# A change to a kernel

A Trainium2 kernel in raw Bass. Each change is traced through the code before it is run; then its result is given, and at the end why.

## The inputs

From the reference program:

~~~python
kernel_name = 'mk_adj_preln_d2_adj_r2_fa68f9'
~~~

The reference program's inputs, by name, type and shape:

~~~text
x: float32 [16, 512, 256]
adj: float32 [512, 512]
L0_gnn_w_qkv: float32 [256, 768]
L0_gnn_w_proj: float32 [256, 256]
L0_gnn_b_proj: float32 [256]
L0_gnn_ln_gamma: float32 [256]
L0_gnn_ln_beta: float32 [256]
L1_gnn_Wq: float32 [256, 256]
L1_gnn_bq: float32 [256]
L1_gnn_Wk: float32 [256, 256]
L1_gnn_bk: float32 [256]
L1_gnn_Wv: float32 [256, 256]
L1_gnn_bv: float32 [256]
L1_gnn_Wo: float32 [256, 256]
L1_gnn_bo: float32 [256]
~~~

## The kernel

This version passes the check below. Parts that the changes do not touch are left out, as marked.

~~~python
import concourse.bass as bass
from concourse import mybir
from contextlib import ExitStack
F32, F16, BF16 = mybir.dt.float32, mybir.dt.float16, mybir.dt.bfloat16
ALU, ACT = mybir.AluOpType, mybir.ActivationFunctionType
PARTS = 128
BATCH, TOKENS, DIM, HEADS = 16, 512, 256, 8
HEAD = DIM // HEADS
UNITS = 2 * BATCH
TILES = TOKENS // PARTS
HALVES = DIM // PARTS
SLOTS, QUARTERS = HEADS, TILES
PAIRS = HEADS // 2
QK_TILES = 4
STACK = 3 * HEAD
W_SCALE = 256.0
ROOT = float(HEAD) ** 0.5
MASKED = -1.0e9 * ROOT
EPS = 1e-5
CONSTS = 16 * 9
QK_BANK = (1, 0, 0, 0)
LAID = 2
STACK_DMAS = 6 * 16
def twice(row):
    return row[:, :].unsqueeze(1).to_broadcast([PARTS, 2, DIM])
class Step:
    def __init__(self, c, i=None, layers=None):
        self.c, self.i, self.layers = c, i, layers
    def has(self, d):
        return self.i is not None or 0 <= self.c + d < UNITS
    def layer(self, d):
        return self.layers if self.i is not None else (self.c + d) // BATCH
    def parity(self, d):
        return (self.c + d) % 2
    def count(self, per_unit, d, extra=0):
        least = per_unit * (self.c + d) + extra
        return least if self.i is None else self.i * (2 * per_unit) + least
    def next(self):
        return Step(self.c + 1, self.i, self.layers)
    def unit(self, d):
        return self.c + d if self.i is None else self.i * 2 + (self.c + d)
def need(engine, semaphore, value):
    if not isinstance(value, int) or value > 0:
        engine.wait_ge(semaphore, value)
def run_steps(engine, step, change=14):
    for t in range(-3, 2):
        step(Step(t))
    with engine.Fori(1, change // 2) as i:
        step(Step(0, i, 0))
        step(Step(1, i, 0))
    for t in range(change, 18):
        step(Step(t))
    with engine.Fori(9, 14) as i:
        step(Step(0, i, 1))
        step(Step(1, i, 1))
    for t in range(28, UNITS + 1):
        step(Step(t))
def build(nc, x, adj, w_qkv0, w_out0, b_out0, gamma, beta, w_qkv1, b_q1, b_k1, b_v1, w_out1, b_out1, out):
    x1 = nc.dram_tensor("x1", [BATCH, TOKENS, DIM], F32).ap()
    w_qkv, w_out = (w_qkv0, w_qkv1), (w_out0, w_out1)
    def tokens(a, b):
        return a.rearrange("b (t p) d -> p b t d", p=PARTS)[:, bass.ds(b, 1), :, :].rearrange("p b t d -> p (b t) d")
    with ExitStack() as ctx:
        def sb(name, shape, dt):
            return ctx.enter_context(nc.sbuf_tensor(name, shape, dt))
        def ps(name):
            return ctx.enter_context(nc.psum_tensor(name, [PARTS, 512], F32))
        def sem(name):
            return ctx.enter_context(nc.semaphore(name))
        ident_f = sb("ident_f", [PARTS, PARTS], F32)
        ident_b = sb("ident_b", [PARTS, PARTS], BF16)
        ident_h = sb("ident_h", [PARTS, PARTS], F16)
        ones = sb("ones", [PARTS, HEAD], F32)
        eps = sb("eps", [PARTS, TILES], F32)
        minus_half = sb("minus_half", [PARTS, TILES], F32)
        mask_q = sb("mask_q", [PARTS, TILES, TOKENS], BF16)
        mask_k = sb("mask_k", [PARTS, TILES, TOKENS], BF16)
        w_hi = [sb(f"w_hi{n}", [PARTS, HALVES, 3 * DIM], F16) for n in range(2)]
        w_lo = [sb(f"w_lo{n}", [PARTS, HALVES, 3 * DIM], F16) for n in range(2)]
        w_o = [sb(f"w_o{n}", [PARTS, HALVES, DIM], F32) for n in range(2)]
        bias_o = [sb(f"bias_o{n}", [PARTS, DIM], F32) for n in range(2)]
        bias_v = sb("bias_v", [PARTS, DIM], F32)
# ... lines 83 to 94 left out
        h_lo = sb("h_lo", [PARTS, TILES, DIM], F16)
        ht_hi = [sb(f"ht_hi{n}", [PARTS, HALVES, TOKENS], F16) for n in range(2)]
        ht_lo = [sb(f"ht_lo{n}", [PARTS, HALVES, TOKENS], F16) for n in range(2)]
        qk_full = sb("qk_full", [PARTS, 2, TOKENS], F32)
        qk_hi = sb("qk_hi", [PARTS, QK_TILES, TOKENS], F16)
        qk_lo = sb("qk_lo", [PARTS, QK_TILES, TOKENS], F16)
        q_stack = [sb(f"q_stack{n}", [PARTS, HEADS, TOKENS], F16) for n in range(2)]
        k_stack = [sb(f"k_stack{n}", [PARTS, HEADS, TOKENS], F16) for n in range(2)]
        unused = sb("unused", [PARTS, 2, TOKENS], BF16)
        row_max = sb("row_max", [PARTS, HEADS, TILES], F32)
        neg_max = sb("neg_max", [4 * TILES, PARTS], F16)
        v = [sb(f"v{n}", [PARTS, TILES, DIM], F32) for n in range(2)]
        prob = sb("prob", [PARTS, HEADS, TILES, TOKENS], F32)
        half_sum = sb("half_sum", [PARTS, 2, TOKENS], F32)
        prob_sum = sb("prob_sum", [PARTS, HEADS, TOKENS], F32)
        heads_raw = sb("heads_raw", [PARTS, TOKENS], F32)
        recip = sb("recip", [PARTS, TOKENS], F32)
        heads_t = sb("heads_t", [PARTS, 2, TOKENS], F32)
        x_res = sb("x_res", [PARTS, TILES, DIM], F32)
        proj = sb("proj", [PARTS, TILES, DIM], F32)
        o_stats = sb("o_stats", [PARTS, TILES, 6], F32)
        o_moments = sb("o_moments", [PARTS, TILES, 2], F32)
        o_var = sb("o_var", [PARTS, TILES], F32)
        o_rstd = sb("o_rstd", [PARTS, TILES], F32)
        staging = prob[:, :, :, :].rearrange("p h k n -> p (h k n)")
        adj_in = staging[:, 0:TILES * TOKENS].rearrange("p (t n) -> p t n", t=TILES)
        W = HALVES * 3 * DIM
        w_in = [staging[:, 2048 + n * W:2048 + (n + 1) * W].rearrange("p (h n) -> p h n", h=HALVES)
# ... lines 123 to 125 left out
        pv = ps("pv")
        denom = ps("denom")
# ... lines 128 to 134 left out
        zeroed, pool_consts, mask_made, mask_turned = (
            sem("zeroed"), sem("pool_consts"), sem("mask_made"), sem("mask_turned"))
        w_high, setup_done = sem("w_high"), sem("setup_done")
        stats_done, moments_done, var_done, rstd_done, shift_done = (
            sem("stats_done"), sem("moments_done"), sem("var_done"), sem("rstd_done"), sem("shift_done"))
        h_done, h_hi_done, h_lo_done = sem("h_done"), sem("h_hi_done"), sem("h_lo_done")
        turned, ht_hi_done, ht_lo_done = sem("turned"), sem("ht_hi_done"), sem("ht_lo_done")
        qk_ready, qk_full_done, qk_hi_done, qk_lo_done = (
            sem("qk_ready"), sem("qk_full_done"), sem("qk_hi_done"), sem("qk_lo_done"))
        score_q_ready, max_done = sem("score_q_ready"), sem("max_done")
        max_turned, neg_max_done = sem("max_turned"), sem("neg_max_done")
        v_ready, v_done = sem("v_ready"), sem("v_done")
        banks_marked, mask_laid = sem("banks_marked"), sem("mask_laid")
        score_k_ready, prob_done = sem("score_k_ready"), sem("prob_done")
        half_done, sum_done = sem("half_done"), sem("sum_done")
        pv_done, denom_ready = sem("pv_done"), sem("denom_ready")
        raw_done, recip_done, heads_done = sem("raw_done"), sem("recip_done"), sem("heads_done")
        proj_ready, proj_done = sem("proj_ready"), sem("proj_done")
        res_biased, res_added = sem("res_biased"), sem("res_added")
        o_stats_done, o_moments_done, o_var_done, o_rstd_done = (
            sem("o_stats_done"), sem("o_moments_done"), sem("o_var_done"), sem("o_rstd_done"))
        scaled_done, result_done = sem("scaled_done"), sem("result_done")
        block = ctx.enter_context(nc.Block())
        @block.sync
        def _(sp):
            sp.dma_start(adj_in, adj.rearrange("(t p) n -> p t n", p=PARTS)).then_inc(adj_loaded, 16)
            for n in range(2):
                sp.dma_start(w_in[n], w_qkv[n].rearrange("(h p) n -> p h n", p=PARTS)).then_inc(w_loaded, 16)
            for n, b_out in enumerate((b_out0, b_out1)):
                sp.dma_start(w_o[n][:], w_out[n].rearrange("(h p) n -> p h n", p=PARTS)).then_inc(consts_loaded, 16)
                sp.dma_start(bias_o[n][:], b_out.partition_broadcast(PARTS)).then_inc(consts_loaded, 16)
            sp.dma_start(bias_v[:], b_v1.partition_broadcast(PARTS)).then_inc(consts_loaded, 16)
            sp.dma_start(gamma_b[:], gamma.partition_broadcast(PARTS)).then_inc(consts_loaded, 16)
            sp.dma_start(beta_b[:], beta.partition_broadcast(PARTS)).then_inc(consts_loaded, 16)
            for n, b in enumerate((b_q1, b_k1)):
                sp.dma_start(bias_qk[:, 2 * n:2 * n + 2], b).then_inc(consts_loaded, 16)
            def stack_pair(t, d, j):
                rows = slice(HEAD * j, HEAD * (j + 1))
                for n, part in enumerate((qk_hi, qk_lo, qk_hi)):
                    sp.dma_start(q_stack[t.parity(d)][HEAD * n:HEAD * (n + 1), 2 * j:2 * j + 2, :],
                                 part[rows, 0:2, :]).then_inc(pair_stacked[j], 16)
                for n, part in enumerate((qk_hi, qk_hi, qk_lo)):
                    sp.dma_start(k_stack[t.parity(d)][HEAD * n:HEAD * (n + 1), 2 * j:2 * j + 2, :],
                                 part[rows, 2:4, :]).then_inc(pair_stacked[j], 16)
            def place_max(t, d, g):
                dst = q_stack[t.parity(d)][STACK:STACK + 1, 4 * g:4 * g + 4, :]
                sp.dma_start(dst.rearrange("o h (t n) -> o (h t) n", n=PARTS),
                             neg_max[:, :]).then_inc(max_placed[g], 16)
            def load_residual(t):
                need(sp, stored, t.count(16, -1))
                b = t.unit(-1) - BATCH * t.layer(-1)
                src = x1 if t.layer(-1) else x
                sp.dma_start(x_res[:], tokens(src, b)).then_inc(res_loaded, 16)
            def store_result(t, d):
                need(sp, result_done, t.count(1, d + 1))
                b = t.unit(d) - BATCH * t.layer(d)
                dst = out if t.layer(d) else x1
                sp.dma_start(tokens(dst, b), x_res[:]).then_inc(stored, 16)
            def step(t):
                if t.has(3):
                    need(sp, h_done, t.count(1, 3))
                    src = x1 if t.layer(3) else x
                    b = t.unit(3) - BATCH * t.layer(3)
                    sp.dma_start(x_in[:], tokens(src, b)).then_inc(x_loaded, 16)
                if t.has(1):
                    need(sp, score_k_ready, t.count(32, 0))
                    stack_pair(t, 1, PAIRS - 1)
                if t.has(0):
                    need(sp, neg_max_done, t.count(2, 1))
                    place_max(t, 0, 1)
                if t.has(-1) and t.layer(-1) and t.layer(-2):
                    load_residual(t)
                if t.has(1):
                    need(sp, neg_max_done, t.count(2, 1, 1))
                    place_max(t, 1, 0)
                change = t.has(-1) and t.layer(-1) and t.layer(-2) == 0
                if change:
                    store_result(t, -2)
                    load_residual(t)
                if t.has(2):
                    need(sp, qk_lo_done, t.count(4, 3))
                    for j in range(PAIRS - 1):
                        if j == 2 and t.has(0):
                            need(sp, score_k_ready, t.count(32, 0, 24))
                        stack_pair(t, 2, j)
                if t.has(-2) and t.layer(-2) == 0 and not change:
                    store_result(t, -2)
                if t.has(-1) and t.layer(-1) == 0:
                    load_residual(t)
                if t.has(-1) and t.layer(-1):
                    store_result(t, -1)
            run_steps(sp, step, BATCH - 4)
            sp.wait_ge(stored, 16 * UNITS)
        @block.gpsimd
        def _(pool):
            for n, m in enumerate((ident_f, ident_b, ident_h)):
                pool.memset(m[:], 0.0).then_inc(zeroed, 1)
            pool.memset(ones[:], 1.0).then_inc(pool_consts, 1)
            pool.memset(minus_half[:], -0.5).then_inc(pool_consts, 1)
            pool.memset(eps[:], EPS).then_inc(pool_consts, 1)
            pool.wait_ge(zeroed, 3)
            for m in (ident_f, ident_b, ident_h):
                pool.affine_select(out=m[:], in_=m[:], compare_op=ALU.not_equal, fill=1.0, base=0,
                                   pattern=[[-1, PARTS]], channel_multiplier=1).then_inc(pool_consts, 1)
            pool.wait_ge(pool_consts, 6)
            pool.wait_ge(consts_loaded, CONSTS)
            def reciprocal_root(t, var_in, var_out, root, semaphores, value):
                pool.tensor_tensor(var_out[:], var_in, eps[:], ALU.add).then_inc(semaphores[0], 1)
                pool.wait_ge(semaphores[0], value)
                pool.tensor_tensor(root[:], var_out[:], minus_half[:], ALU.pow).then_inc(semaphores[1], 1)
            def sum_head(t, h):
                need(pool, prob_done, t.count(32, 0, 4 * h + 4))
                need(pool, sum_done, t.count(8, 0, h))
                pool.tensor_tensor(half_sum[:], prob[:, h, 0:2, :], prob[:, h, 2:4, :], ALU.add).then_inc(half_done, 1)
                pool.wait_ge(half_done, t.count(8, 0, h + 1))
                need(pool, denom_ready, t.count(2, -1, h // 4 + 1))
                pool.tensor_tensor(prob_sum[:, h, :], half_sum[:, 0, :], half_sum[:, 1, :], ALU.add).then_inc(sum_done, 1)
            def bias_residual(t, d):
                need(pool, res_loaded, t.count(16, d + 1))
                for k in range(2):
                    add = twice(bias_o[1] if t.layer(d) else beta_b)
                    pool.tensor_tensor(x_res[:, 2 * k:2 * k + 2, :], x_res[:, 2 * k:2 * k + 2, :], add,
                                       ALU.add).then_inc(res_biased, 1)
            def step(t):
                for s in range(SLOTS):
                    if s == 2 and t.has(-2) and t.layer(-2) == 0:
                        bias_residual(t, -2)
                        need(pool, proj_done, t.count(2, -1))
                        need(pool, res_biased, t.count(2, -1))
                        pool.tensor_tensor(x_res[:], x_res[:], proj[:], ALU.add).then_inc(res_added, 1)
                    if s == 3 and t.has(-2) and t.layer(-2) == 0:
                        need(pool, o_moments_done, t.count(4, -1))
                        need(pool, result_done, t.count(1, -2))
                        reciprocal_root(t, o_moments[:, :, 1], o_var, o_rstd, (o_var_done, o_rstd_done), t.count(1, -1))
                    if s == 6 and t.has(3):
                        need(pool, moments_done, t.count(4, 4))
                        need(pool, h_done, t.count(1, 3))
                        reciprocal_root(t, moments[:, :, 1], var_eps, rstd, (var_done, rstd_done), t.count(1, 4))
                    if s == 6 and t.has(-1) and t.layer(-1):
                        bias_residual(t, -1)
                    if t.has(0):
                        sum_head(t, s)
            run_steps(pool, step)
        @block.scalar
        def _(act):
            def h_of(t, k):
                if k == 0:
                    need(act, shift_done, t.count(1, 3))
                    need(act, h_lo_done, t.count(2, 2))
                for n in (2 * k, 2 * k + 1):
                    last = nc.scalar.activation(h_full[:, n, :], x_in[:, n, :], ACT.Relu,
                                                bias=shift[:, n:n + 1], scale=rstd[:, n:n + 1])
                if k == 1:
                    last.then_inc(h_done, 1)
            def h_high(t, k):
                act.wait_ge(h_done, t.count(1, 3))
                need(act, turned, t.count(2, 2))
                nc.scalar.activation(h_hi[:, 2 * k:2 * k + 2, :], h_full[:, 2 * k:2 * k + 2, :], ACT.Copy
                                     ).then_inc(h_hi_done, 1)
            def qk_of(t, m):
                need(act, qk_ready, t.count(4, 2, m + 1))
                need(act, qk_lo_done, t.count(4, 2, m - 1))
                bias = bias_qk[:, m:m + 1] if t.layer(2) else 0.0
                nc.scalar.activation(qk_full[:, m % 2, :], work[QK_BANK[m]][:], ACT.Identity, bias=bias,
                                     scale=1.0 / W_SCALE).then_inc(qk_full_done, 1)
                for j in range(PAIRS):
                    need(act, pair_stacked[j], t.count(STACK_DMAS, 2))
                nc.scalar.activation(qk_hi[:, m, :], work[QK_BANK[m]][:], ACT.Identity, bias=bias,
                                     scale=1.0 / W_SCALE).then_inc(qk_hi_done, 1)
            def lay_mask(t, n):
                s, q = divmod(n, QUARTERS)
                if q < LAID:
                    need(act, prob_done, t.count(32, 0, n - 1))
                    nc.scalar.activation(score_k[q % 2][:], mask_k[:, q, :], ACT.Copy).then_inc(mask_laid, 1)
            def step(t):
                for s in range(SLOTS):
                    for q in range(QUARTERS):
                        if s == 0 and q in (0, 1) and t.has(2):
                            h_of(t, q)
                        if s == 0 and q in (2, 3) and t.has(2):
                            h_high(t, q - 2)
                        if s == 2 and q == 1 and t.has(2):
                            need(act, turned, t.count(2, 3))
                            need(act, v_ready, t.count(2, 1) if t.has(0) else 0)
                            nc.scalar.activation(ht_lo[t.parity(2)][:].rearrange("p h n -> p (h n)"),
                                                 work[0][:].bitcast(F16), ACT.Copy).then_inc(ht_lo_done, 1)
                        if 3 <= s < 3 + QK_TILES and q == 0 and t.has(2):
                            qk_of(t, s - 3)
                        if t.has(0):
                            need(act, score_k_ready, t.count(32, 0, 4 * s + q + 1))
                            if q == 0:
                                need(act, pv_done, t.count(8, -1, 4 * (s // 4 + 1)))
                                need(act, half_done, t.count(8, -1, s + 1))
                            nc.scalar.activation(prob[:, s, q, :], score_k[q % 2][:], ACT.Exp,
                                                 scale=1.0 / ROOT).then_inc(prob_done, 1)
                        n = 4 * s + q + 2
                        if n < 32 and t.has(0):
                            lay_mask(t, n)
                        if n >= 32 and t.has(1):
                            lay_mask(t.next(), n - 32)
                        if q == 3 and ((s == 3 and t.has(-1)) or (s == 7 and t.has(0))):
                            done = t.count(2, 0) if s == 3 else t.count(2, 0, 1)
                            need(act, pv_done, t.count(8, 0) if s == 3 else t.count(8, 0, 4))
                            need(act, heads_done, done - 1)
                            nc.scalar.activation(heads_raw[:], pv[:], ACT.Copy).then_inc(raw_done, 1)
            act.wait_ge(setup_done, 6)
            act.wait_ge(banks_marked, 1)
            run_steps(act, step)
        @block.vector
        def _(dve):
            tiles_asked = dve.alloc_register("tiles_asked")
            dve.reg_mov(tiles_asked, 0)
            for n in range(2):
                nc.vector.memset(k_stack[n][STACK:STACK + 1, :, :], 1.0).then_inc(setup_done, 1)
            dve.wait_ge(adj_loaded, 16)
            nc.vector.tensor_scalar(mask_q[:], adj_in, 0.0, MASKED, ALU.is_equal, ALU.mult).then_inc(mask_made, 1)
            dve.wait_ge(w_loaded, 32)
            for n in range(2):
                nc.vector.tensor_scalar(w_hi[n][:], w_in[n], W_SCALE, None, ALU.mult).then_inc(w_high, 1)
                dve.wait_ge(w_high, n + 1)
                nc.vector.scalar_tensor_tensor(
                    w_lo[n][:].rearrange("p h n -> p (h n)"), w_in[n].rearrange("p h n -> p (h n)"), W_SCALE,
                    w_hi[n][:].rearrange("p h n -> p (h n)"), ALU.mult, ALU.subtract).then_inc(setup_done, 1)
            for n in range(2):
                dve.wait_ge(mask_turned, n + 1)
                nc.vector.tensor_copy(mask_k[:, 2 * n:2 * n + 2, :].rearrange("p t n -> p (t n)"),
                                      work[n][:].bitcast(BF16)).then_inc(setup_done, 1)
            dve.wait_ge(setup_done, 6)
            dve.wait_ge(consts_loaded, CONSTS)
            dve.wait_ge(pool_consts, 6)
            def tile_stats(t, source, st, semaphore, k):
                for n in (2 * k, 2 * k + 1):
                    nc.vector.bn_stats(st[:, n, :], source[:, n, :]).then_inc(semaphore, 1)
            def tile_moments(t, st, mom, semaphores, value):
                dve.wait_ge(semaphores[0], value)
                nc.vector.memset(flag[:], 0.0)
                for n in range(TILES):
                    nc.vector.bn_aggr(mom[:, n, :], st[:, n, :]).then_inc(semaphores[1], 1)
            def max_of(t, s, q):
                if q == 0 and s % 4 == 0:
                    need(dve, max_turned, t.count(2, 0, s // 4 + 1))
                dve.reg_add(tiles_asked, tiles_asked, 1)
                dve.wait_ge(setup_done, 6)
                dve.wait_ge(score_q_ready, tiles_asked)
                nc.vector.tensor_tensor_reduce(out=unused[:, q % 2, :], in0=score_q[q % 2][:], in1=mask_q[:, q, :],
                                               scale=1.0, scalar=-3.0e38, op0=ALU.add, op1=ALU.max,
                                               accum_out=row_max[:, s, q:q + 1]).then_inc(max_done, 1)
            def negate_max(t, d, g):
                need(dve, max_turned, t.count(2, d, g + 1))
                need(dve, max_placed[1 - g], t.count(16, d, 16 * g))
                nc.vector.tensor_scalar(neg_max[:], work[1 - g][0:4 * TILES, 0:PARTS], -1.0, None,
                                        ALU.mult).then_inc(neg_max_done, 1)
            def reciprocals(t, d, g, k):
                if k == 0:
                    need(dve, denom_ready, t.count(2, d, g + 1))
                    need(dve, heads_done, t.count(2, d, g))
                columns = slice(PARTS * k, PARTS * (k + 1))
                nc.vector.reciprocal(recip[:, columns], denom[:, columns]).then_inc(recip_done, 1)
            def normalise(t, d, g):
                need(dve, recip_done, t.count(8, d, 4 * (g + 1)))
                need(dve, raw_done, t.count(2, d, g + 1))
                need(dve, proj_ready, t.count(2, d))
                nc.vector.tensor_tensor(heads_t[:, g, :], heads_raw[:], recip[:], ALU.mult).then_inc(heads_done, 1)
            def take_v(t, k):
                need(dve, v_ready, t.count(2, 0, k + 1))
                need(dve, pv_done, t.count(8, -1))
                dst = v[t.parity(0)][:, 2 * k:2 * k + 2, :]
                bank = work[1 - k][:].rearrange("p (t n) -> p t n", t=2)
                if t.layer(0):
                    nc.vector.scalar_tensor_tensor(dst, bank, 1.0 / W_SCALE, twice(bias_v),
                                                   ALU.mult, ALU.add).then_inc(v_done, 1)
                else:
                    nc.vector.tensor_scalar(dst, bank, 1.0 / W_SCALE, None, ALU.mult).then_inc(v_done, 1)
            def take_projection(t, k):
                need(dve, proj_ready, t.count(2, -1, k + 1))
                tiles = slice(2 * k, 2 * k + 2)
                bank = work[1 - k][:].rearrange("p (t n) -> p t n", t=2)
                if t.layer(-1):
# ... lines 413 to 415 left out
                    if k == 1:
                        need(dve, proj_done, t.count(2, 0))
                        nc.vector.memset(flag[:], 0.0).then_inc(result_done, 1)
                else:
                    need(dve, result_done, t.count(1, -1))
                    nc.vector.tensor_tensor(proj[:, tiles, :], bank, twice(bias_o[0]), ALU.add).then_inc(proj_done, 1)
            def scale_0(t, k):
                need(dve, res_added, t.count(1, -1))
                for n in (2 * k, 2 * k + 1):
                    nc.vector.scalar_tensor_tensor(proj[:, n, :], proj[:, n, :], o_moments[:, n, 0:1], gamma_b[:],
                                                   ALU.subtract, ALU.mult).then_inc(scaled_done, 1)
            def finish_0(t, k):
                need(dve, o_rstd_done, t.count(1, -1))
                for n in (2 * k, 2 * k + 1):
                    need(dve, scaled_done, t.count(4, -2, n + 1))
                    last = nc.vector.scalar_tensor_tensor(x_res[:, n, :], proj[:, n, :], o_rstd[:, n:n + 1],
                                                          x_res[:, n, :], ALU.mult, ALU.add)
                if k == 1:
                    last.then_inc(result_done, 1)
            def work_of(t, s, q):
                at = (s, q)
# ... lines 437 to 452 left out
                if at == (1, 0) and t.has(0):
                    take_v(t, 0)
                if at == (1, 2) and t.has(0):
                    take_v(t, 1)
                if at == (3, 1) and finishing:
                    need(dve, scaled_done, t.count(4, -2))
                    need(dve, o_rstd_done, t.count(1, -2))
                    tile_moments(t, o_stats, o_moments, (o_stats_done, o_moments_done), t.count(4, -1))
                if at in ((2, 0), (2, 1)) and t.has(2):
                    need(dve, turned, t.count(2, 2, 1))
                    need(dve, v_ready, t.count(2, 1) if t.has(0) else 0)
                    nc.vector.tensor_copy(ht_hi[t.parity(2)][:, q, :],
                                          work[1][:].bitcast(F16).rearrange("p (h n) -> p h n", h=HALVES)[:, q, :]
                                          ).then_inc(ht_hi_done, 1)
                for k, place in enumerate(((1, 3), (2, 2), (2, 3), (3, 0))):
                    if at == place and t.has(-1):
                        reciprocals(t, -1, 0, k)
                if 3 <= s < 3 + QK_TILES and q == 2 and t.has(2):
                    m = s - 3
                    need(dve, qk_hi_done, t.count(4, 2, m + 1))
                    for j in range(PAIRS):
                        need(dve, pair_stacked[j], t.count(STACK_DMAS, 2))
                    nc.vector.tensor_tensor(qk_lo[:, m, :], qk_full[:, m % 2, :], qk_hi[:, m, :],
                                            ALU.subtract).then_inc(qk_lo_done, 1)
                if at == (3, 3) and t.has(-1):
                    normalise(t, -1, 0)
                if at == (4, 0) and t.has(3):
                    need(dve, x_loaded, t.count(16, 4))
                    need(dve, moments_done, t.count(4, 3))
                    tile_stats(t, x_in, stats, stats_done, 0)
                if at == (4, 1) and t.has(3):
                    tile_stats(t, x_in, stats, stats_done, 1)
                if at == (4, 2) and t.has(1):
                    negate_max(t, 1, 0)
                for k, place in enumerate(((4, 3), (5, 0), (5, 1), (5, 3))):
                    if at == place and t.has(-1):
                        reciprocals(t, -1, 1, k)
                if at == (5, 2) and t.has(3):
                    need(dve, shift_done, t.count(1, 3))
                    tile_moments(t, stats, moments, (stats_done, moments_done), t.count(4, 4))
                if at == (6, 0) and t.has(-1):
                    normalise(t, -1, 1)
                last = t.i is None and t.c == BATCH + 1
                places = ((4, 3), (5, 0), (5, 1), (5, 2)) if last else ((6, 1), (6, 3), (7, 0), (7, 1))
                for k, place in enumerate(places):
                    if at == place and finishing:
                        scale_0(t, k) if k < 2 else finish_0(t, k - 2)
                if at == (7, 2) and t.has(-1):
                    take_projection(t, 0)
                if at == (7, 3) and t.has(3):
                    need(dve, rstd_done, t.count(1, 4))
                    nc.vector.scalar_tensor_tensor(shift[:], moments[:, :, 0], -1.0, rstd[:],
                                                   ALU.mult, ALU.mult).then_inc(shift_done, 1)
            def step(t):
                for s in range(SLOTS):
                    for q in range(QUARTERS):
                        if t.has(1):
                            max_of(t, s, q)
                        work_of(t, s, q)
                if t.has(-1):
                    take_projection(t, 1)
            run_steps(dve, step)
        @block.tensor
        def _(pe):
            pe.wait_ge(pool_consts, 6)
            pe.wait_ge(mask_made, 1)
            for n in range(2):
                turned_mask = work[n][:].bitcast(BF16).rearrange("p (t n) -> p t n", t=2)
                for k in range(2):
                    for q in range(TILES):
                        key = PARTS * (2 * n + k)
                        last = nc.tensor.transpose(turned_mask[:, k, PARTS * q:PARTS * (q + 1)],
                                                   mask_q[:, q, key:key + PARTS], ident_b[:])
                last.then_inc(mask_turned, 1)
            pe.wait_ge(setup_done, 6)
            pe.wait_ge(consts_loaded, CONSTS)
            for bank in score_k:
                last = nc.tensor.matmul(bank[:], ident_b[:], mask_k[:, 0, :], start=True, stop=True)
            last.then_inc(banks_marked, 1)
            def scores_by_key(t, s, q):
                if s % 4 == 0 and q == 0:
                    need(pe, max_placed[s // 4], t.count(16, 1))
                bank = score_k[q % 2]
                if q < LAID:
                    need(pe, mask_laid, t.count(LAID * SLOTS, 0, LAID * s + q + 1))
                else:
                    need(pe, prob_done, t.count(32, 0, 4 * s + q - 1))
                    nc.tensor.matmul(bank[:], ident_b[:], mask_k[:, q, :], start=True, stop=False)
                nc.tensor.matmul(bank[:], k_stack[t.parity(0)][0:STACK + 1, s, PARTS * q:PARTS * (q + 1)],
                                 q_stack[t.parity(0)][0:STACK + 1, s, :], start=False, stop=True,
                                 skip_group_check=q < LAID).then_inc(score_k_ready, 1)
            def scores_by_query(t, s, q):
                if s % 2 == 0 and q == 0:
                    need(pe, pair_stacked[s // 2], t.count(STACK_DMAS, 2))
                need(pe, max_done, t.count(32, 1, 4 * s + q - 1))
                nc.tensor.matmul(score_q[q % 2][:], q_stack[t.parity(1)][0:STACK, s, PARTS * q:PARTS * (q + 1)],
                                 k_stack[t.parity(1)][0:STACK, s, :], start=True, stop=True
                                 ).then_inc(score_q_ready, 1)
            def times_v(t, d, g, k):
                if k == 0:
                    need(pe, prob_done, t.count(32, d, 16 * (g + 1)))
                    need(pe, v_done, t.count(2, d + 1))
                    need(pe, raw_done, t.count(2, d, g))
                for j in range(4):
                    h = 4 * g + j
                    last = nc.tensor.matmul(pv[HEAD * j:HEAD * (j + 1), :], v[t.parity(d)][:, k, HEAD * h:HEAD * (h + 1)],
                                            prob[:, h, k, :], start=(k == 0), stop=(k == TILES - 1))
                last.then_inc(pv_done, 1)
            def sum_rows(t, d, g):
                need(pe, sum_done, t.count(8, d, 4 * (g + 1)))
                need(pe, recip_done, t.count(8, d, 4 * g))
                for j in range(4):
                    last = nc.tensor.matmul(denom[HEAD * j:HEAD * (j + 1), :], ones[:], prob_sum[:, 4 * g + j, :],
                                            start=True, stop=True)
                last.then_inc(denom_ready, 1)
            def turn_h(t, part, bank):
                dst = work[bank][:].bitcast(F16).rearrange("p (h n) -> p h n", h=HALVES)
                for k in range(HALVES):
                    for n in range(TILES):
                        last = nc.tensor.transpose(dst[:, k, PARTS * n:PARTS * (n + 1)],
                                                   part[:, n, PARTS * k:PARTS * (k + 1)], ident_h[:])
                last.then_inc(turned, 1)
            def qk_terms(t):
                hi, lo = w_hi[t.layer(2)], w_lo[t.layer(2)]
                p = t.parity(2)
                return [(w, ht, k) for w, ht in ((hi, ht_hi[p]), (lo, ht_hi[p]), (hi, ht_lo[p])) for k in range(HALVES)]
            def project_qk(t, m, part):
                terms = qk_terms(t)
                for n in range(3 * part, 3 * part + 3):
                    w, ht, k = terms[n]
                    last = nc.tensor.matmul(work[QK_BANK[m]][:], w[:, k, PARTS * m:PARTS * (m + 1)], ht[:, k, :],
                                            start=(n == 0), stop=(n == 5))
                if part == 1:
                    last.then_inc(qk_ready, 1)
            def project_v(t, n):
                hi, lo = w_hi[t.layer(0)], w_lo[t.layer(0)]
                p = t.parity(0)
                terms = [(w, ht, k) for w, ht in ((hi, ht_hi[p]), (lo, ht_hi[p]), (hi, ht_lo[p])) for k in range(HALVES)]
                dst = work[1 - n // 2][:].rearrange("p (t n) -> p t n", t=2)[:, n % 2, :]
                for i, (w, ht, k) in enumerate(terms):
                    last = nc.tensor.matmul(dst, ht[:, k, PARTS * n:PARTS * (n + 1)], w[:, k, 2 * DIM:3 * DIM],
                                            start=(i == 0), stop=(i == 5))
                if n % 2:
                    last.then_inc(v_ready, 1)
            def turn_max(t, d, g):
                need(pe, max_done, t.count(32, d, 16 * (g + 1)))
                nc.tensor.matmul(work[1 - g][0:4 * TILES, 0:PARTS],
                                 row_max[:, 4 * g:4 * g + 4, :].rearrange("p h t -> p (h t)"), ident_f[:],
                                 start=True, stop=True).then_inc(max_turned, 1)
            def project_out(t, n):
                dst = work[1 - n // 2][:].rearrange("p (t n) -> p t n", t=2)[:, n % 2, :]
                for half in range(HALVES):
                    last = nc.tensor.matmul(dst, heads_t[:, half, PARTS * n:PARTS * (n + 1)],
                                            w_o[t.layer(-1)][:, half, :], start=(half == 0), stop=(half == 1))
                if n % 2:
                    last.then_inc(proj_ready, 1)
            def banks_free(t):
                for semaphore, per, d, extra in ((ht_hi_done, 2, 2, 0), (ht_lo_done, 1, 2, 0), (qk_hi_done, 4, 2, 0),
                                                 (v_done, 2, 0, 0), (neg_max_done, 2, 0, 1), (proj_done, 2, -1, 0)):
                    need(pe, semaphore, min(t.count(per, d, extra), per * UNITS))
            def step(t):
                if t.i is None and (t.c < 2 or t.c > UNITS - 4):
                    banks_free(t)
                for s in range(SLOTS):
                    for q in range(QUARTERS):
                        if t.has(0):
                            scores_by_key(t, s, q)
                        if t.has(1):
                            scores_by_query(t, s, q)
                        if q == 1 and s < 4 and t.has(-1):
                            times_v(t, -1, 1, s)
                        if q == 1 and s >= 4 and t.has(0):
                            times_v(t, 0, 0, s - 4)
                        if (s, q) == (4, 0) and t.has(-1):
                            sum_rows(t, -1, 1)
                        if (s, q) == (7, 3) and t.has(0):
                            sum_rows(t, 0, 0)
                        if (s, q) == (0, 0) and t.has(0):
                            need(pe, proj_done, t.count(2, -1, -1))
                            project_v(t, 0)
                        if (s, q) == (0, 1) and t.has(0):
                            need(pe, proj_done, t.count(2, -1))
                            turn_max(t, 0, 1)
# ... lines 636 to 681 left out
def kernel(**inputs):
# ... lines 683 to 686 left out
    def even_odd(w):
        return np.concatenate([w.reshape(DIM, PAIRS, 2, HEAD)[:, :, g, :].reshape(DIM, -1) for g in range(2)], 1)
    def by_head_tile(b):
        return np.ascontiguousarray(b.reshape(PAIRS, 2, HEAD).transpose(0, 2, 1).reshape(-1, 2))
# ... lines 691 to 703 left out
    for name, value in arrays.items():
        arrays[name] = np.ascontiguousarray(value)
        args[name] = nc.dram_tensor(name, value.shape, mybir.dt.from_np(value.dtype), kind="ExternalInput").ap()
    out = nc.dram_tensor("out", (BATCH, TOKENS, DIM), mybir.dt.float32, kind="ExternalOutput").ap()
# ... lines 708 to 711 left out
~~~

## The check

Each version is built for the chip and then run in the instruction-level simulator with its race detector on. The run must end, and the outputs must be finite and agree with the reference within bounds. A version can fail by a data race, a semaphore race, a deadlock, NaN or inf, wrong values, a read of memory that it has not written, or a refusal by the build. The simulator fills memory that was never written with NaN and refuses most reads of bytes that still belong to an earlier tile.

## Change 1, to the kernel above

~~~diff
--- before.py
+++ after.py
@@ -20,6 +20,7 @@
 CONSTS = 16 * 9
 QK_BANK = (1, 0, 0, 0)
 LAID = 2
+POOL_CONSTS = 7
 STACK_DMAS = 6 * 16
 def twice(row):
     return row[:, :].unsqueeze(1).to_broadcast([PARTS, 2, DIM])
@@ -57,6 +58,7 @@
         step(Step(t))
 def build(nc, x, adj, w_qkv0, w_out0, b_out0, gamma, beta, w_qkv1, b_q1, b_k1, b_v1, w_out1, b_out1, out):
     x1 = nc.dram_tensor("x1", [BATCH, TOKENS, DIM], F32).ap()
+    recip_rows = nc.dram_tensor("recip_rows", [HEADS, TOKENS], F32).ap()
     w_qkv, w_out = (w_qkv0, w_qkv1), (w_out0, w_out1)
     def tokens(a, b):
         return a.rearrange("b (t p) d -> p b t d", p=PARTS)[:, bass.ds(b, 1), :, :].rearrange("p b t d -> p (b t) d")
@@ -70,7 +72,7 @@
         ident_f = sb("ident_f", [PARTS, PARTS], F32)
         ident_b = sb("ident_b", [PARTS, PARTS], BF16)
         ident_h = sb("ident_h", [PARTS, PARTS], F16)
-        ones = sb("ones", [PARTS, HEAD], F32)
+        pick = sb("pick", [PARTS, 2, HEAD], F32)
         eps = sb("eps", [PARTS, TILES], F32)
         minus_half = sb("minus_half", [PARTS, TILES], F32)
         mask_q = sb("mask_q", [PARTS, TILES, TOKENS], BF16)
@@ -107,8 +109,8 @@
         prob = sb("prob", [PARTS, HEADS, TILES, TOKENS], F32)
         half_sum = sb("half_sum", [PARTS, 2, TOKENS], F32)
         prob_sum = sb("prob_sum", [PARTS, HEADS, TOKENS], F32)
-        heads_raw = sb("heads_raw", [PARTS, TOKENS], F32)
-        recip = sb("recip", [PARTS, TOKENS], F32)
+        recip = [sb(f"recip{g}", [PARTS, TOKENS], F32) for g in range(2)]
+        sums = sb("sums", [PARTS, HEADS * TOKENS // PARTS], F32)
         heads_t = sb("heads_t", [PARTS, 2, TOKENS], F32)
         x_res = sb("x_res", [PARTS, TILES, DIM], F32)
         proj = sb("proj", [PARTS, TILES, DIM], F32)
@@ -148,7 +150,10 @@
         score_k_ready, prob_done = sem("score_k_ready"), sem("prob_done")
         half_done, sum_done = sem("half_done"), sem("sum_done")
         pv_done, denom_ready = sem("pv_done"), sem("denom_ready")
-        raw_done, recip_done, heads_done = sem("raw_done"), sem("recip_done"), sem("heads_done")
+        sums_out, sums_turned = sem("sums_out"), sem("sums_turned")
+        recip_done, recip_saved = sem("recip_done"), sem("recip_saved")
+        recip_spread = [sem(f"recip_spread{g}") for g in range(2)]
+        raw_done, heads_done = sem("raw_done"), sem("heads_done")
         proj_ready, proj_done = sem("proj_ready"), sem("proj_done")
         res_biased, res_added = sem("res_biased"), sem("res_added")
         o_stats_done, o_moments_done, o_var_done, o_rstd_done = (
@@ -180,6 +185,18 @@
                 dst = q_stack[t.parity(d)][STACK:STACK + 1, 4 * g:4 * g + 4, :]
                 sp.dma_start(dst.rearrange("o h (t n) -> o (h t) n", n=PARTS),
                              neg_max[:, :]).then_inc(max_placed[g], 16)
+            def turn_sums(t):
+                need(sp, sums_out, t.count(1, 0))
+                for g in range(2):
+                    rows = recip[0][g:PARTS:HEAD, :].rearrange("j (c n) -> j c n", c=PARTS // HEADS)
+                    sp.dma_start(sums[64 * g:64 * (g + 1), :], rows).then_inc(sums_turned, 16)
+                need(sp, recip_done, t.count(1, 0))
+                sp.dma_start(recip_rows.rearrange("h (c n) -> (h c) n", c=PARTS // HEADS), sums[:, :]
+                             ).then_inc(recip_saved, 16)
+                need(sp, recip_saved, t.count(16, 0))
+                for g in range(2):
+                    rows = recip_rows[4 * g:4 * g + 4, :].unsqueeze(1).to_broadcast([4, HEAD, TOKENS])
+                    sp.dma_start(recip[g][:, :], rows).then_inc(recip_spread[g], 16)
             def load_residual(t):
                 need(sp, stored, t.count(16, -1))
                 b = t.unit(-1) - BATCH * t.layer(-1)
@@ -202,6 +219,8 @@
                 if t.has(0):
                     need(sp, neg_max_done, t.count(2, 1))
                     place_max(t, 0, 1)
+                if t.has(-1):
+                    turn_sums(t)
                 if t.has(-1) and t.layer(-1) and t.layer(-2):
                     load_residual(t)
                 if t.has(1):
@@ -229,14 +248,16 @@
         def _(pool):
             for n, m in enumerate((ident_f, ident_b, ident_h)):
                 pool.memset(m[:], 0.0).then_inc(zeroed, 1)
-            pool.memset(ones[:], 1.0).then_inc(pool_consts, 1)
+            pool.memset(pick[:], 0.0).then_inc(zeroed, 1)
             pool.memset(minus_half[:], -0.5).then_inc(pool_consts, 1)
             pool.memset(eps[:], EPS).then_inc(pool_consts, 1)
-            pool.wait_ge(zeroed, 3)
+            pool.wait_ge(zeroed, 4)
+            for g in range(2):
+                pool.memset(pick[:, g, g:g + 1], 1.0).then_inc(pool_consts, 1)
             for m in (ident_f, ident_b, ident_h):
                 pool.affine_select(out=m[:], in_=m[:], compare_op=ALU.not_equal, fill=1.0, base=0,
                                    pattern=[[-1, PARTS]], channel_multiplier=1).then_inc(pool_consts, 1)
-            pool.wait_ge(pool_consts, 6)
+            pool.wait_ge(pool_consts, POOL_CONSTS)
             pool.wait_ge(consts_loaded, CONSTS)
             def reciprocal_root(t, var_in, var_out, root, semaphores, value):
                 pool.tensor_tensor(var_out[:], var_in, eps[:], ALU.add).then_inc(semaphores[0], 1)
@@ -327,16 +348,20 @@
                                 need(act, half_done, t.count(8, -1, s + 1))
                             nc.scalar.activation(prob[:, s, q, :], score_k[q % 2][:], ACT.Exp,
                                                  scale=1.0 / ROOT).then_inc(prob_done, 1)
+                        if (s, q) == (2, 3) and t.has(-1):
+                            need(act, denom_ready, t.count(2, 0))
+                            need(act, heads_done, t.count(2, -1))
+                            nc.scalar.activation(recip[0][:], denom[:], ACT.Copy).then_inc(sums_out, 1)
                         n = 4 * s + q + 2
                         if n < 32 and t.has(0):
                             lay_mask(t, n)
                         if n >= 32 and t.has(1):
                             lay_mask(t.next(), n - 32)
                         if q == 3 and ((s == 3 and t.has(-1)) or (s == 7 and t.has(0))):
-                            done = t.count(2, 0) if s == 3 else t.count(2, 0, 1)
                             need(act, pv_done, t.count(8, 0) if s == 3 else t.count(8, 0, 4))
-                            need(act, heads_done, done - 1)
-                            nc.scalar.activation(heads_raw[:], pv[:], ACT.Copy).then_inc(raw_done, 1)
+                            if s == 7:
+                                need(act, proj_ready, t.count(2, 0))
+                            nc.scalar.activation(heads_t[:, 1 if s == 3 else 0, :], pv[:], ACT.Copy).then_inc(raw_done, 1)
             act.wait_ge(setup_done, 6)
             act.wait_ge(banks_marked, 1)
             run_steps(act, step)
@@ -361,7 +386,7 @@
                                       work[n][:].bitcast(BF16)).then_inc(setup_done, 1)
             dve.wait_ge(setup_done, 6)
             dve.wait_ge(consts_loaded, CONSTS)
-            dve.wait_ge(pool_consts, 6)
+            dve.wait_ge(pool_consts, POOL_CONSTS)
             def tile_stats(t, source, st, semaphore, k):
                 for n in (2 * k, 2 * k + 1):
                     nc.vector.bn_stats(st[:, n, :], source[:, n, :]).then_inc(semaphore, 1)
@@ -384,17 +409,13 @@
                 need(dve, max_placed[1 - g], t.count(16, d, 16 * g))
                 nc.vector.tensor_scalar(neg_max[:], work[1 - g][0:4 * TILES, 0:PARTS], -1.0, None,
                                         ALU.mult).then_inc(neg_max_done, 1)
-            def reciprocals(t, d, g, k):
-                if k == 0:
-                    need(dve, denom_ready, t.count(2, d, g + 1))
-                    need(dve, heads_done, t.count(2, d, g))
-                columns = slice(PARTS * k, PARTS * (k + 1))
-                nc.vector.reciprocal(recip[:, columns], denom[:, columns]).then_inc(recip_done, 1)
+            def reciprocals(t):
+                need(dve, sums_turned, t.count(32, 0))
+                nc.vector.reciprocal(sums[:], sums[:]).then_inc(recip_done, 1)
             def normalise(t, d, g):
-                need(dve, recip_done, t.count(8, d, 4 * (g + 1)))
+                need(dve, recip_spread[g], t.count(16, d + 1))
                 need(dve, raw_done, t.count(2, d, g + 1))
-                need(dve, proj_ready, t.count(2, d))
-                nc.vector.tensor_tensor(heads_t[:, g, :], heads_raw[:], recip[:], ALU.mult).then_inc(heads_done, 1)
+                nc.vector.tensor_tensor(heads_t[:, g, :], heads_t[:, g, :], recip[g][:], ALU.mult).then_inc(heads_done, 1)
             def take_v(t, k):
                 need(dve, v_ready, t.count(2, 0, k + 1))
                 need(dve, pv_done, t.count(8, -1))
@@ -464,9 +485,6 @@
                     nc.vector.tensor_copy(ht_hi[t.parity(2)][:, q, :],
                                           work[1][:].bitcast(F16).rearrange("p (h n) -> p h n", h=HALVES)[:, q, :]
                                           ).then_inc(ht_hi_done, 1)
-                for k, place in enumerate(((1, 3), (2, 2), (2, 3), (3, 0))):
-                    if at == place and t.has(-1):
-                        reciprocals(t, -1, 0, k)
                 if 3 <= s < 3 + QK_TILES and q == 2 and t.has(2):
                     m = s - 3
                     need(dve, qk_hi_done, t.count(4, 2, m + 1))
@@ -474,7 +492,7 @@
                         need(dve, pair_stacked[j], t.count(STACK_DMAS, 2))
                     nc.vector.tensor_tensor(qk_lo[:, m, :], qk_full[:, m % 2, :], qk_hi[:, m, :],
                                             ALU.subtract).then_inc(qk_lo_done, 1)
-                if at == (3, 3) and t.has(-1):
+                if at == (5, 3) and t.has(-1):
                     normalise(t, -1, 0)
                 if at == (4, 0) and t.has(3):
                     need(dve, x_loaded, t.count(16, 4))
@@ -484,9 +502,8 @@
                     tile_stats(t, x_in, stats, stats_done, 1)
                 if at == (4, 2) and t.has(1):
                     negate_max(t, 1, 0)
-                for k, place in enumerate(((4, 3), (5, 0), (5, 1), (5, 3))):
-                    if at == place and t.has(-1):
-                        reciprocals(t, -1, 1, k)
+                if at == (4, 0) and t.has(-1):
+                    reciprocals(t)
                 if at == (5, 2) and t.has(3):
                     need(dve, shift_done, t.count(1, 3))
                     tile_moments(t, stats, moments, (stats_done, moments_done), t.count(4, 4))
@@ -514,7 +531,7 @@
             run_steps(dve, step)
         @block.tensor
         def _(pe):
-            pe.wait_ge(pool_consts, 6)
+            pe.wait_ge(pool_consts, POOL_CONSTS)
             pe.wait_ge(mask_made, 1)
             for n in range(2):
                 turned_mask = work[n][:].bitcast(BF16).rearrange("p (t n) -> p t n", t=2)
@@ -560,10 +577,11 @@
                 last.then_inc(pv_done, 1)
             def sum_rows(t, d, g):
                 need(pe, sum_done, t.count(8, d, 4 * (g + 1)))
-                need(pe, recip_done, t.count(8, d, 4 * g))
+                if g == 0:
+                    need(pe, sums_out, t.count(1, d))
                 for j in range(4):
-                    last = nc.tensor.matmul(denom[HEAD * j:HEAD * (j + 1), :], ones[:], prob_sum[:, 4 * g + j, :],
-                                            start=True, stop=True)
+                    last = nc.tensor.matmul(denom[HEAD * j:HEAD * (j + 1), :], pick[:, g, :],
+                                            prob_sum[:, 4 * g + j, :], start=(g == 0), stop=(g == 1))
                 last.then_inc(denom_ready, 1)
             def turn_h(t, part, bank):
                 dst = work[bank][:].bitcast(F16).rearrange("p (h n) -> p h n", h=HALVES)
@@ -623,7 +641,7 @@
                             times_v(t, -1, 1, s)
                         if q == 1 and s >= 4 and t.has(0):
                             times_v(t, 0, 0, s - 4)
-                        if (s, q) == (4, 0) and t.has(-1):
+                        if (s, q) == (1, 3) and t.has(-1):
                             sum_rows(t, -1, 1)
                         if (s, q) == (7, 3) and t.has(0):
                             sum_rows(t, 0, 0)
~~~

### Trace

1. The hunks, in order.
 - `POOL_CONSTS = 7`; DRAM tensor `recip_rows` [8, 512].
 - `ones` becomes `pick` [128, 2, 32]. `heads_raw` goes, `recip` becomes two buffers, and `sums` [128, 32] is added.
 - New semaphores: `sums_out`, `sums_turned`, `recip_saved`, `recip_spread[0..1]`.
 - SP: `turn_sums`, called after `place_max(t, 0, 1)`.
 - Pool: zeroing of `pick`, then two columns of ones.
 - ACT: copy of `denom` into `recip[0]` at (2,3); `pv` now goes straight into `heads_t`.
 - DVE: one `reciprocals` at (4,0), `normalise` in place, group 0 moved to (5,3).
 - PE: `sum_rows` accumulates both groups; group 1 moves to (1,3).

2. Constants. Pool increments `pool_consts` for minus_half, eps, two columns and three identities: 7, the new constant. `zeroed` gets three identities plus `pick`: 4, and `wait_ge(zeroed, 4)` precedes the columns. PE and DVE wait for 7. `pick[:, g, :]` therefore has ones only in column g, written before any matmul.

3. Space. `ones` 128 B becomes `pick` 256 B, `heads_raw` 2048 B is exchanged for the second `recip`, and `sums` adds 128 B. Growth is 256 B per partition. Some allocations are in left-out lines, so no exact total can be formed. Five new semaphores are few against the 256 on the core, of which some are reserved.

4. Does accumulation over two calls in `denom` hold? Group 0 at (7,3) runs with `start=True, stop=False` over four quadrants, giving row 32j the sum of head j and other rows zero. Group 1 at (1,3) of the next step runs with `start=False`, adding head 4+j to row 32j+1. The Trainium skill's PSUM page says a first_mm clears bits per bank and written quadrant, so the four j groups are independent. No printed matmul touches `denom` in between. All 128 rows are written, so ACT's full copy meets no unwritten data.

5. Is `denom` protected? For step c, ACT waits `denom_ready` 2c: unit c-1 contributes 2(c-1)+1 and 2c. The next `start=True` at PE (7,3) waits `sums_out` count(1,0) = c, which ACT reaches at (2,3). At c=0 nothing is waited for; at c=1 the values are 2 and 1; at c=32 they are 64 and 32, with has(-1) true on PE and ACT. No bank conflict.

6. `prob_sum` reuse. Pool waits `denom_ready` 2(c-1)+h//4+1: 2c-1 for heads 0-3, 2c for heads 4-7. Those are the reading matmuls of unit c-1. Closed.

7. Counts in `turn_sums` at c=1, 10, 32. `sums_out` 1, 10, 32. `sums_turned` gains 32 per unit, and DVE waits 32c: 32, 320, 1024. Both DMAs share this semaphore, but the wait asks for the full total, and the next pair is issued only after `recip_done` c and `recip_saved` 16c. `recip_spread[g]` has one DMA per unit; `normalise` with d=-1 waits count(16, 0) = 16c. No partial sum meets a wait.

8. Layout. `recip[0][g:PARTS:HEAD, :]` takes partitions g, 32+g, 64+g, 96+g, split into 16 chunks of 32; row 64g+16j+c of `sums` is chunk c of head 4g+j. `recip_rows` viewed as (h c) n has row 16h+c, which agrees with h=4g+j. The spread repeats row 4g+j over 32 partitions, so partition 32j+r gets head 4g+j. `times_v` puts head 4g+j at `pv[32j:32j+32]`. The product matches.

9. Are the DMA operands legal? [4,16,32] to [64,32] and [4,32,512] to [128,512] have equal element counts, 2048 and 65536, with unequal dimension counts. The partition step of 32 rows sits in dim 0, which the Trainium skill's DMA page requires for SBUF; the last dim is contiguous, and a repeated source is allowed. Whether the builder insists on equal shapes is not printed; `place_max` moves [16,128] into [1,16,128], so at least one rank difference is accepted. A residual risk remains.

10. Is `recip[0]` overwritten while in use? ACT's copy for unit c-1 waits `heads_done` 2(c-1): both products of unit c-2 are finished. SP's reads finish before DVE's `sums_turned` wait, hence before `recip_done`, hence before the spread writes. `recip[1]` is covered by the same `heads_done` to `sums_out` chain.

11. `sums` and `recip_rows`. The next load of `sums` follows `recip_saved`, so its previous reader has landed. The next save to `recip_rows` follows `recip_done` of a DVE instruction issued after `normalise` waited both `recip_spread` values of the previous unit; `heads_done` also passes through ACT to SP. The DRAM readers are finished.

12. `heads_t` hazards, since the old waits on `heads_done` and `proj_ready` left. ACT at s=7 of step c writes slot 0 after `proj_ready` 2c, meaning projections of units 0..c-1. ACT at s=3 of step c writes slot 1 with no such wait: does `project_out` of unit c-2 still read it? ACT's own s=7 wait in step c-1 asked for 2(c-1), which covers it. At c=32 the earlier wait was 62, covering unit 30. `raw_done` is 2u+1 and 2u+2, as `normalise` asks.

13. Can SP stall the rest? Before `turn_sums` it has issued x_in, the last pair and `place_max(t, 0, 1)`, so PE reaches s=4 and DVE (4,0) with those supplied. ACT (2,3) waits PE (1,3), which waits `sum_done` 8c from the previous step. Pool's layer-1 residual of step c-1 follows that step's own `turn_sums`, which needs DVE (4,0) of c-1. No edge returns. `place_max(t, 1, 0)` needs DVE (4,2), after `reciprocals` and before either `normalise`.

14. ACT (7,3) waits for `proj_ready` 2c. The calls of `project_out` are left out. DVE's `normalise` at (5,3) and (6,0) does not need that ACT copy; ACT has already done exp (7,3) and laid the next two masks. PE first needs the resulting `raw_done` at (0,1) of the next step, where `turn_max` already reuses `work[0]`, so the projection must precede it. No cycle appears on printed lines.

15. Step 3 can be sharpened: the printed buffers with plausible ones for the omitted names come to roughly 210,000 B of about 212,800, so the 256 B growth should fit, though the omitted lines prevent certainty.

16. Weighing. Counts, layout and reuse close. The riskiest new access is ACT's copy into `heads_t[:, 1, :]`, closed by `need(act, proj_ready, t.count(2, 0))` in the preceding step. The unequal DMA shapes and hidden projection calls are what remain. The forecast is a pass.

Verdict before the run: it passes the check (chance of passing: 79 in 100).

### Result

The version passed the check.

## Why change 1 passed

A near version deadlocked:

~~~text
DeadlockException: Deadlock detected!
simulate(): machine quiescent with 24 timeline(s) still parked — deadlock:
  Core 0: ACT waits for DVE, DVE waits for PE, PE waits for ACT.
  The program has branches, so an instruction said to be still to come may never run.
  Core 0: ACT is stuck at I-2276 (Activation, kernel.py:365): heads_done (Sem154) is 0 and must be >= 1. DVE I-5316 (TensorTensor, kernel.py:420) would add 1, but comes 37 instructions after I-5271, where DVE is stuck; 27 more instructions would add to it.
[cut]
~~~

From that version to this one:

~~~diff
--- before.py
+++ after.py
@@ -110,5 +110,4 @@
         half_sum = sb("half_sum", [PARTS, 2, TOKENS], F32)
         prob_sum = sb("prob_sum", [PARTS, HEADS, TOKENS], F32)
-        heads_raw = sb("heads_raw", [PARTS, TOKENS], F32)
         recip = [sb(f"recip{g}", [PARTS, TOKENS], F32) for g in range(2)]
         sums = sb("sums", [PARTS, HEADS * TOKENS // PARTS], F32)
@@ -360,8 +359,8 @@
                             lay_mask(t.next(), n - 32)
                         if q == 3 and ((s == 3 and t.has(-1)) or (s == 7 and t.has(0))):
-                            done = t.count(2, 0) if s == 3 else t.count(2, 0, 1)
                             need(act, pv_done, t.count(8, 0) if s == 3 else t.count(8, 0, 4))
-                            need(act, heads_done, done - 1)
-                            nc.scalar.activation(heads_raw[:], pv[:], ACT.Copy).then_inc(raw_done, 1)
+                            if s == 7:
+                                need(act, proj_ready, t.count(2, 0))
+                            nc.scalar.activation(heads_t[:, 1 if s == 3 else 0, :], pv[:], ACT.Copy).then_inc(raw_done, 1)
             act.wait_ge(setup_done, 6)
             act.wait_ge(banks_marked, 1)
@@ -417,6 +416,5 @@
                 need(dve, recip_spread[g], t.count(16, d + 1))
                 need(dve, raw_done, t.count(2, d, g + 1))
-                need(dve, proj_ready, t.count(2, d))
-                nc.vector.tensor_tensor(heads_t[:, g, :], heads_raw[:], recip[g][:], ALU.mult).then_inc(heads_done, 1)
+                nc.vector.tensor_tensor(heads_t[:, g, :], heads_t[:, g, :], recip[g][:], ALU.mult).then_inc(heads_done, 1)
             def take_v(t, k):
                 need(dve, v_ready, t.count(2, 0, k + 1))
~~~

The easiest place to break was the ACT copy of `pv` at (3,3), because the change moves `normalise(t, -1, 0)` from (3,3) to (5,3) on DVE. The near version kept one `heads_raw` and `need(act, heads_done, done - 1)`. At c=1, s=3 that asks for 1, which only the moved product can give.

ACT therefore stops before `raw_done` reaches 2. PE likely parks at (4,1) in `times_v`, whose `need(pe, raw_done, t.count(2, d, g))` asks for 2. DVE then likely parks at `max_of` for (4,2), short of (5,3). The message gives the ring ACT, DVE, PE and says `heads_done` is 0 and must be at least 1; the part shown does not print the PE and DVE waits.

The passing line writes `heads_t[:, 1 if s == 3 else 0, :]`: each group has its own slot, so the (3,3) copy needs no product of group 0. Reuse is held by `need(act, proj_ready, t.count(2, 0))` at s=7, which also covers slot 1 in the next step. The rule comes from the code: an engine runs its stream in order, so a wait must not need an instruction queued behind its own dependents.

The trace in hindsight. The forecast was right. Step 12 decided it: slot reuse is covered by the s=7 wait, 62 at c=31. Step 5 is false in "At c=32 they are 64 and 32": the group 0 call needs `t.has(0)`, false at c=32, so no wait for 32 is issued there; the last is 31 at c=31. Steps 13 and 14 looked for cycles but never set the move to (5,3) against the (3,3) copy, the break the near version shows. Step 14 rested on the left-out `project_out` calls and step 15 on guessed buffers. The pass settles the DMA shapes of step 9, the space of step 15 and the cycle doubt of step 14 for the checker; a chip was not run.

To carry over. When a consumer is moved later in one engine's stream, check every wait on its semaphore in other engines: a single staging buffer whose refill waits for that consumer can close a ring, as `heads_raw` did.
